# A change to a kernel

A Trainium2 kernel in raw Bass. Each change is traced through the code before it is run; then its result is given, and at the end why.

## The inputs

The reference program's inputs, by name, type and shape:

~~~text
x: float32 [4096, 256]
src: int32 [65536]
dst: int32 [65536]
edge_attr_16: float32 [65536, 16]
edge_weight: float32 [65536]
L0_gnn_vn_emb0: float32 [256]
L0_gnn_We: float32 [5, 16, 256]
L0_gnn_be: float32 [5, 256]
L0_gnn_W1: float32 [5, 256, 512]
L0_gnn_b1: float32 [5, 512]
L0_gnn_W2: float32 [5, 512, 256]
L0_gnn_b2: float32 [5, 256]
L0_gnn_bn_g: float32 [5, 256]
L0_gnn_bn_b: float32 [5, 256]
L0_gnn_bn_m: float32 [5, 256]
L0_gnn_bn_v: float32 [5, 256]
L0_gnn_Wv1: float32 [4, 256, 256]
L0_gnn_bv1: float32 [4, 256]
L0_gnn_vn_g: float32 [4, 256]
L0_gnn_vn_b: float32 [4, 256]
L0_gnn_vn_m: float32 [4, 256]
L0_gnn_vn_v: float32 [4, 256]
L0_gnn_Wv2: float32 [4, 256, 256]
L0_gnn_bv2: float32 [4, 256]
L1_gnn_W_rel: float32 [256, 256]
L1_gnn_b_rel: float32 [256]
L1_gnn_W_root: float32 [256, 256]
L1_gnn_gamma: float32 [256]
L1_gnn_beta: float32 [256]
L2_gnn_W: float32 [256, 256]
L2_gnn_att_src: float32 [8, 32]
L2_gnn_att_dst: float32 [8, 32]
L2_gnn_bias: float32 [256]
L3_gnn_W1: float32 [256, 256]
L3_gnn_b1: float32 [256]
L3_gnn_W2: float32 [256, 256]
L3_gnn_b2: float32 [256]
L3_gnn_W3: float32 [256, 256]
L3_gnn_b3: float32 [256]
~~~

## The kernel

This version passes the check below. Parts that the changes do not touch are left out, as marked.

~~~python
import numpy as np
import concourse.bass as bass
from concourse import mybir
from contextlib import ExitStack
F32 = mybir.dt.float32
I32 = mybir.dt.int32
ALU = mybir.AluOpType
ACT = mybir.ActivationFunctionType
AX = mybir.AxisListType
P = 128
N = 4096
D = 256
# ... lines 13 to 16 left out
HEADS = 8
# ... lines 18 to 28 left out
GW = D + HEADS
AW = D + HEADS + 1
RW = AW + 3
# ... lines 32 to 35 left out
def build(nc, x, src, dst, edge_attr, edge_weight, vn_emb0, We, be, W1, b1, W2, b2, bn_g, bn_b, bn_m, bn_v,
# ... lines 37 to 39 left out
    with ctx:
# ... lines 41 to 51 left out
        H = sb("H", [P, NB * D])
        AGG = sb("AGG", [P, NB * AW])
        Y = sb("Y", [P, NB * D])
# ... lines 55 to 58 left out
        S = sb("S", [P, U, P])
# ... lines 60 to 87 left out
        tab = sb("tab", [P, 2, GW])
# ... lines 89 to 93 left out
        stats = sb("stats", [P, NB, 6])
# ... lines 95 to 154 left out
        f_tab, f_stored = sem("f_tab"), sem("f_stored")
# ... lines 156 to 193 left out
        def copied(o, i):
            return nc.vector.tensor_scalar(o, i, 1.0, None, ALU.mult)
# ... lines 196 to 244 left out
        def edge_pass(kind, k, loads=None, first_work=None, first_dve=None, side=None):
            with nc.Block() as block:
# ... lines 247 to 298 left out
                def _(dve):
                    nc.vector.memset(AGG[:, :], 0.0)
# ... lines 301 to 307 left out
                    def add_sums():
                        b = nc.s_assert_within(dve.snap(last_blk), 0, NB - 1,
                                               skip_runtime_bounds_check_because="a unit's block")
                        a = AGG[:, bass.ds(b * AW, D)]
# ... lines 312 to 332 left out
        def message_pass(l, loads, loads_behind, first_work, w2, own_loads, next_be):
            Hc, Hn = (H, Y) if l % 2 == 0 else (Y, H)
            tmp = shared[:, 8 * D:9 * D]
            def block_of(t, b, pitch=D):
                return t[:, bass.ds(b * pitch, D)]
            def a_block(b):
                return nc.s_assert_within(b, 0, NB - 1, skip_runtime_bounds_check_because="a block of the octet")
            with nc.Block() as block:
# ... lines 341 to 439 left out
                def _(act):
                    nc.scalar.copy(whole(AGG, D, AW), whole(Hc)).then_inc(sums_start, 1)
# ... lines 442 to 456 left out
                    def move(n, b1, b2):
                        act.wait_ge(f_tab, n)
                        if next_be is not None:
                            act.dma_start(tables[(l + 1) % 2][bass.ds(b2 * P, P), :], tab[:, 0, 0:D]
                                          ).then_inc(f_stored, 16)
                        else:
                            act.dma_start(tab[:, 0, 0:D], x[bass.ds(b1 * P, P), :]).then_inc(f_stored, 16)
                    def norm_step(b):
                        if next_be is None:
                            k = act.snap(nn_act)
                            act.wait_ge(n_tab, k)
                            act.dma_start(tables[(l + 1) % 2][bass.ds(b * P, P), :], tab[:, 1, 0:D]
# ... lines 469 to 505 left out
                    else:
# ... lines 507 to 510 left out
                        act.dma_start(tables[(l + 1) % 2][(NB - 1) * P:NB * P, :], tab[:, 1, 0:D]
# ... lines 512 to 519 left out
                def _(dve):
# ... lines 521 to 530 left out
                    def add_sums():
                        a = block_of(AGG, last(), AW)
# ... lines 533 to 536 left out
                    def put_in(n, b):
                        dve.wait_ge(f_turned, n)
                        copied(tin[:, 0, :], block_of(AGG, b, AW)).then_inc(f_in, 1)
                    def normalise(b):
                        k = dve.snap(nn_dve)
                        hn = block_of(Hn, b)
# ... lines 543 to 545 left out
                        nc.vector.tensor_scalar(hn, hn, mv[:, 0, 0:1], rstd[:, 0:1], ALU.subtract, ALU.mult)
                        dve.drain()
                        dve.wait_ge(n_stored, k * 16)
                        copied(tab[:, 1, 0:D], hn).then_inc(n_tab, 1)
                        dve.drain()
                        dve.reg_add(nn_dve, nn_dve, 1)
                    def finish(n, b, before):
                        hn = block_of(Hn, b)
                        if next_be is None:
                            normalise(before)
                        if next_be is not None:
                            nc.vector.scalar_tensor_tensor(hn, tmp, 0.0, block_of(Hc, b), ALU.max, ALU.add)
                            dve.drain()
                            dve.wait_ge(f_stored, n * 16)
                            nc.vector.tensor_tensor(tab[:, 0, 0:D], hn, next_be[:, :], ALU.add).then_inc(f_tab, 1)
                            nc.vector.tensor_tensor(hn, hn, vn[:, :], ALU.add)
                        else:
                            nc.vector.tensor_tensor(hn, tmp, block_of(Hc, b), ALU.add)
                            dve.drain()
                            dve.wait_ge(f_stored, n * 16)
                            nc.vector.tensor_tensor(hn, hn, tab[:, 0, 0:D], ALU.add).then_inc(f_tab, 1)
                            dve.drain()
                            nc.vector.bn_stats(stats[:, 0, :], hn)
                            dve.drain()
                            nc.vector.bn_aggr(mv[:, 0, :], stats[:, 0, :]).then_inc(n_in, 1)
# ... lines 571 to 630 left out
        def conv_pass(n, k, bias, w, loads=None):
            final = n == 2
            def block_of(t, b, pitch=D):
                return t[:, bass.ds(b * pitch, D)]
            def a_block(b):
                return nc.s_assert_within(b, 0, NB - 1, skip_runtime_bounds_check_because="a block of the octet")
            with nc.Block() as block:
# ... lines 638 to 671 left out
                                    if u % 4 == 0:
                                        pe.wait_ge(onehot_ready, c + u + 4)
                                    ins = nc.tensor.matmul(psA[:, 0:D], S[:, u, :], ring[:, q, 0:D],
                                                           start=(u == 0), stop=(u == U - 1))
                                    if u == 0 and first:
                                        ins.then_inc(octet_free, 1)
                                    if u % 4 == 3:
                                        ins.then_inc(onehot_used, 4)
                                pe.reg_add(npe, npe, U)
                            unit(True)
                            with pe.If(cnt > 1):
                                with pe.Fori(1, cnt):
                                    m = pe.snap(nf_pe)
                                    unit(False)
                                    if not final:
                                        turn(m)
                                        result(m)
                                    pe.reg_add(nf_pe, nf_pe, 1)
                    if not final:
                        m = pe.snap(nf_pe)
                        turn(m)
                        result(m)
                        pe.drain()
                        pe.sem_inc(f_turned, 1)
                        pe.sem_inc(f_result, 1)
                    pe.reg_add(nf_pe, nf_pe, 2)
                @block.scalar
                def _(act):
                    nc.scalar.copy(whole(AGG, D, AW), whole(Y)).then_inc(sums_start, 1)
                    act.reg_mov(done_act[0], 0)
                    act.reg_mov(done_act[1], 0)
                    def copy(m):
                        if final:
                            act.wait_ge(f_in, m)
                            nc.scalar.activation(rstd[:, 0:1], mv[:, 0, 1:2],
                                                 ACT.Sqrt, bias=eps[:, 0:1]).then_inc(f_copied, 1)
                        else:
                            act.wait_ge(f_turned, m + 1)
                            nc.scalar.activation(tT[:, 0, :], psT[:, 0:D], ACT.Relu).then_inc(f_copied, 1)
                    def move(m, b):
                        act.wait_ge(f_tab, m)
                        act.dma_start((out if final else tables[(n + 1) % 2])[bass.ds(b * P, P), :], tab[:, 0, 0:D]
                                      ).then_inc(f_stored, 16)
                    with act.Fori(0, NG) as i:
                        for ob in range(OB):
                            lo, cnt = span_of(act, OB * i + ob)
                            next_indices(act, k, i, ob)
                            with act.If(cnt > 1):
                                with act.Fori(1, cnt) as j:
                                    m = act.snap(nf_act)
                                    copy(m)
                                    move(m, a_block(act.snap(done_act[0])))
                                    act.reg_mov(done_act[0], a_block(lo + j - 1))
                                    act.reg_add(nf_act, nf_act, 1)
                    m = act.snap(nf_act)
                    copy(m)
                    move(m, a_block(act.snap(done_act[0])))
                    if not final:
                        act.drain()
                        act.sem_inc(f_copied, 1)
                    move(m + 1, NB - 1)
                    act.reg_add(nf_act, nf_act, 2)
                    act.wait_ge(f_stored, act.snap(nf_act) * 16)
                    act.sem_inc(loads_seen, 1)
                @block.vector
                def _(dve):
                    nc.vector.memset(psA[:, 0:D], 0.0)
                    dve.reg_mov(last_blk, 0)
                    dve.reg_mov(done_dve[0], 0)
                    if final:
                        nc.vector.tensor_tensor(whole(H), whole(H), over(bias), ALU.add)
                    dve.drain()
                    dve.wait_ge(sums_start, L + n + 1)
                    def last():
                        return a_block(dve.snap(last_blk))
                    def dinv_of(b):
                        return dinv[:, bass.ds(b, 1)]
                    def add_sums():
                        a = block_of(AGG, last(), AW)
                        return nc.vector.tensor_tensor(a, a, psA[:, 0:D], ALU.add)
# ... lines 752 to 760 stand in the diff
                            dve.wait_ge(f_turned, m)
                            nc.vector.scalar_tensor_tensor(tin[:, 0, :], a, dinv_of(b), bias, ALU.mult, ALU.add
                                                           ).then_inc(f_in, 1)
                    def finish(m, b):
                        if final:
                            dve.wait_ge(f_copied, m)
# ... lines 767 to 773 stand in the diff
                            dve.wait_ge(f_result, m)
                            nc.vector.tensor_scalar(block_of(Y, b), psO[:, 0:D], dinv_of(b), None, ALU.mult
                                                    ).then_inc(f_used, 1)
                            dve.drain()
                            dve.wait_ge(f_stored, m * 16)
                            copied(tab[:, 0, 0:D], block_of(Y, b)).then_inc(f_tab, 1)
                    with dve.Fori(0, NG) as i:
                        for ob in range(OB):
                            h = OB * i + ob
                            lo, cnt = span_of(dve, h)
                            def unit(blk):
                                c = dve.snap(nd)
                                one_hots(dve, h, blk, c, 0)
                                dve.wait_ge(onehot_used, c + U)
                                dve.wait_ge(unit_added, c + U)
                                add_sums().then_inc(unit_added, U)
                                one_hots(dve, h, blk, c, 1)
                                dve.reg_add(nd, nd, U)
                            unit(lo)
                            dve.reg_mov(last_blk, lo)
                            with dve.If(cnt > 1):
                                with dve.Fori(1, cnt) as j:
                                    m = dve.snap(nf_dve)
                                    b = a_block(lo + j)
                                    unit(b)
                                    dve.drain()
                                    finish(m, a_block(dve.snap(done_dve[0])))
                                    put_in(m, last())
                                    dve.reg_mov(done_dve[0], last_blk)
                                    dve.reg_mov(last_blk, b)
                                    dve.reg_add(nf_dve, nf_dve, 1)
                                    dve.drain()
                    c = dve.snap(nd)
                    m = dve.snap(nf_dve)
                    dve.wait_ge(onehot_used, c + U)
                    dve.wait_ge(unit_added, c + U)
                    add_sums()
                    dve.drain()
                    finish(m, a_block(dve.snap(done_dve[0])))
                    dve.drain()
                    put_in(m, last())
                    finish(m + 1, last())
                    dve.drain()
                    if not final:
                        dve.sem_inc(f_in, 1)
                    dve.reg_add(nf_dve, nf_dve, 2)
        def attention_pass(k, loads):
            W = 3 * 2 * HEADS
            W2 = 2 * HEADS
            PW = 3 * HEADS + 1
            found = small[:, 0:U * W2].rearrange("p (u h) -> p u h", u=U)
            zeros = stk_f[:, 3 * U * P // 2:2 * U * P].bitcast(BF16)[:, 0:U * W]
            turnedS = [psE[:, 512 * g:512 * g + 256].bitcast(BF16) for g in range(2)]
            sT, dT = psE[:, 1024:1024 + P], psE[:, 1024 + P:1024 + 2 * P]
            runT, lastT = psE[:, 1536:1536 + P], psE[:, 1536 + P:1536 + 2 * P]
            GT, DT = GTp[:, P:2 * P], DTp[:, P:2 * P]
            AR = 2 * U
            hot_sets = [flat(t[:, :, :]).bitcast(BF16).rearrange("p (u e) -> p u e", u=U) for t in (tin, tT, tT2)]
            offsets = [small2[:, U * n:U * n + U] for n in range(3)]
            picks_b = scale_row[:, 0:MT * PW // 2].bitcast(BF16).rearrange("p (t w) -> p t w", w=PW)
            rest_f = flat(picks[:, :, :])[:, 0:P].rearrange("p (t h) -> p t h", h=HEADS)
            FLAG = 2.0 ** 126
            shift_now, shift_new, decay = vn[:, :], be_in[:, :], be_row[:, :]
            am, ad = flat(a_max[:, :, :]), flat(a_dst[:, :, :])
            def heads(t):
                return t.rearrange("p (b h) -> p b h", h=HEADS)
            def high(ap):
                halves = ap.bitcast(BF16).rearrange("p (e two) -> p e two", two=2)
                return halves[:, :, 1:2].rearrange("p e o -> p (e o)")
            def sums_bank(eng, c):
                start = nc.s_assert_within((c & U) * (512 // U), 0, 512,
                                           skip_runtime_bounds_check_because="0 or 512")
                return psAT[:, bass.ds(eng.snap(start), AW)]
            def in_range(b):
                return nc.s_assert_within(b, 0, NB - 1, skip_runtime_bounds_check_because="a block of the octet")
            def step_on(i, n):
                if isinstance(i, int):
                    return i + n
                return nc.s_assert_within(i + n, 0, NG - 1, skip_runtime_bounds_check_because="below NG") if n else i
            def ahead(i, ob, by, work):
# ... lines 854 to 865 left out
            with nc.Block() as block:
# ... lines 867 to 910 left out
                def _(pe):
# ... lines 912 to 978 left out
                    def step(i, ob, picking):
                        h = OB * i + ob
                        n = 2 * (i + 1) + ob
                        def sums(c, first, u0, u1):
                            bank = sums_bank(pe, c)
                            for u in range(u0, u1):
# ... lines 985 to 989 left out
                                ins = nc.tensor.matmul(bank, S_att[ob if first else OB][:, u, :],
                                                       ring[:, AR + U * (ob % 2) + u, 0:AW],
# ... lines 992 to 1122 left out
                def _(dve):
# ... lines 1124 to 1127 left out
                    nc.vector.tensor_copy(a_max[:, :, :], whole(AGG, HEADS, AW, D))
                    nc.vector.memset(psT[:, 0:AW], 0.0)
# ... lines 1130 to 1142 left out
                    def scan(n):
# ... lines 1144 to 1147 left out
                        with dve.If(uns > 0):
# ... lines 1149 to 1151 left out
                            with dve.Fori(1, P) as s:
                                nc.vector.tensor_tensor(pen[:, :], DT, DTp[:, bass.ds(P - s, P)], ALU.is_equal)
                                dve.drain()
                                nc.vector.tensor_scalar(pen[:, :], pen[:, :], 1.0, BIG, ALU.subtract, ALU.mult)
# ... lines 1156 to 1162 left out
                                nc.vector.tensor_tensor(last[:, :], last[:, :], pen[:, :], ALU.mult)
                                dve.drain()
                        with dve.Else():
# ... lines 1166 to 1168 left out
                            nc.vector.tensor_scalar(pen[:, :], pen[:, :], -BIG, None, ALU.mult)
# ... lines 1170 to 1172 left out
                        nc.vector.tensor_tensor(run[:, :], run[:, :], last[:, :], ALU.mult).then_inc(runs_ready, 1)
                        number(n + 1)
                    def split_picks(n):
# ... lines 1176 to 1179 left out
                        nc.vector.tensor_scalar(picks_b[:, :, PW - 1:PW],
                                                lastT.rearrange("p (t h) -> p t h", h=HEADS)[:, :, 0:1],
                                                FLAG, None, ALU.mult)
# ... lines 1183 to 1219 left out
                    def new_shift():
                        nc.vector.tensor_tensor(shift_new, am, ad, ALU.add)
                        dve.drain()
                        nc.vector.scalar_tensor_tensor(shift_new, shift_new, 0.2, shift_new, ALU.mult, ALU.max)
# ... lines 1224 to 1229 left out
                    def rescale(i):
# ... lines 1231 to 1235 left out
                        def unit(b, first):
                            f = decay[:, bass.ds(b * HEADS, HEADS)]
                            a = AGG[:, bass.ds(b * AW, D)].rearrange("p (h c) -> p h c", h=HEADS)
                            nc.vector.tensor_tensor(a, a, f.unsqueeze(2).to_broadcast([P, HEADS, C]), ALU.mult)
                            a = AGG[:, bass.ds(b * AW + D, HEADS)]
                            nc.vector.tensor_tensor(a, a, f, ALU.mult)
                        units(dve, lo, count, unit)
                        dve.drain()
                    def add_sums():
# ... lines 1245 to 1247 left out
                        a = AGG[:, bass.ds(in_range(dve.snap(last_blk)) * AW, AW)]
# ... lines 1249 to 1267 left out
                    def exponents(i, ob):
# ... lines 1269 to 1276 left out
                        nc.vector.scalar_tensor_tensor(al[:, :, :], al[:, :, :], 0.2, al[:, :, :],
                                                       ALU.mult, ALU.max)
# ... lines 1279 to 1281 left out
                    def step(i, ob, picking):
# ... lines 1283 to 1285 left out
                        for g in range(2):
                            r = row_slots(ob)[:, 4 * g:4 * g + 4, :]
                            hv = r[:, :, 0:D].rearrange("p u (h c) -> p u h c", h=HEADS)
                            nc.vector.tensor_tensor(
                                hv, hv, r[:, :, D:GW].unsqueeze(3).to_broadcast([P, 4, HEADS, C]),
                                ALU.mult).then_inc(weighed, 4)
# ... lines 1292 to 1326 left out
                    nc.vector.memset(whole(AGG, HEADS, AW, D), 1.0)
                    nc.vector.memset(whole(AGG, 1, AW, GW), 0.0)
                    nc.vector.tensor_tensor(shift_now, am, ad, ALU.add)
                    dve.drain()
                    nc.vector.scalar_tensor_tensor(shift_now, shift_now, 0.2, shift_now, ALU.mult, ALU.max)
# ... lines 1332 to 1482 left out
        with nc.Block() as block:
            @block.sync
            def _(sp):
# ... lines 1486 to 1489 left out
                sp.dma_start(AGG[:, 0:NO * P].rearrange("p (h v) -> p h v", v=P),
# ... lines 1491 to 1521 left out
            def _(act):
# ... lines 1523 to 1525 left out
                for c in range(4):
                    act.dma_start(whole(H)[:, 8 * c:8 * c + 8, :],
                                  x.rearrange("(b p) f -> p b f", p=P)[:, 8 * c:8 * c + 8, :]).then_inc(x_in[c], 16)
            @block.vector
            def _(dve):
# ... lines 1531 to 1539 left out
                nc.vector.memset(ring[:, :, AW - 1:RW], 1.0)
# ... lines 1541 to 1576 left out
        on_vector([
# ... lines 1578 to 1587 left out
            lambda: nc.vector.tensor_scalar(mixed, last_of, -1.0, NB - 1.0, ALU.mult, ALU.add),
            lambda: nc.vector.scalar_tensor_tensor(last_of, mixed, flag, last_of, ALU.mult, ALU.add),
            lambda: nc.vector.scalar_tensor_tensor(mixed, first_of, flag, first_of, ALU.mult, ALU.subtract),
            lambda: nc.vector.tensor_tensor(last_of, last_of, mixed, ALU.add),
            lambda: nc.vector.tensor_scalar_add(last_of, last_of, 1.0),
            lambda: nc.vector.scalar_tensor_tensor(mixed, last_of, float(NB), mixed, ALU.mult, ALU.subtract),
# ... lines 1594 to 1663 left out
        with nc.Block() as block:
# ... lines 1665 to 1670 left out
            def _(dve):
# ... lines 1672 to 1676 left out
                for c in range(4):
                    dve.wait_ge(x_in[c], 16)
                    nc.vector.tensor_tensor(blocks(Y, c), blocks(H, c), over(be_row[:, :], 8), ALU.add
                                            ).then_inc(table_made, 1)
                dve.wait_ge(features_in, 16)
                for hp in range(NO // 2):
                    if hp % 8 == 4:
                        nc.vector.tensor_tensor(blocks(H, hp // 8), blocks(H, hp // 8), over(vn[:, :], 8), ALU.add)
                    ea = AGG[:, 2 * P * hp:2 * P * hp + 2 * P]
# ... lines 1686 to 1733 left out
            def _(sp):
# ... lines 1735 to 1738 left out
                for c in range(4):
                    sp.wait_ge(table_made, c + 1)
                    sp.dma_start(node_view[:, 8 * c:8 * c + 8, :], whole(Y)[:, 8 * c:8 * c + 8, :]
# ... lines 1742 to 1753 left out
        def layer(l, last_layer):
# ... lines 1755 to 1764 left out
            def first_pe(pe):
                if not last_layer:
                    now = H if l % 2 == 0 else Y
# ... lines 1768 to 1792 left out
            def first_dve(dve):
# ... lines 1794 to 1799 left out
                chain(lambda: nc.vector.tensor_copy(ab, we_rep[:, :]),
# ... lines 1801 to 1803 left out
                      lambda: nc.vector.tensor_scalar(a, ab, wpart[:, 0:1], None, ALU.mult),
                      lambda: nc.vector.scalar_tensor_tensor(a, bb, wpart[:, 1:2], a, ALU.mult, ALU.add))
                nc.vector.scalar_tensor_tensor(we_stk[:, :], c, wpart[:, 2:3], a, ALU.mult, ALU.add
                                               ).then_inc(we_split, 1)
                dve.wait_ge(roots, l + 1)
                chain(lambda: nc.vector.reciprocal(rows[:, 0, :], rows[:, 0, :]),
                      lambda: nc.vector.tensor_tensor(scale_row[:, :], rows[:, 0, :], rows[:, 1, :], ALU.mult),
                      lambda: nc.vector.tensor_tensor(bias_row[:, :], rows[:, 4, :], rows[:, 2, :], ALU.subtract),
                      lambda: nc.vector.tensor_tensor(bias_row[:, :], bias_row[:, :], scale_row[:, :], ALU.mult),
                      lambda: nc.vector.tensor_tensor(bias_row[:, :], bias_row[:, :], rows[:, 3, :], ALU.add),
                      lambda: nc.vector.tensor_tensor(w2[:, :, :], w2[:, :, :], over(scale_row[:, :], 4), ALU.mult))
                if last_layer:
                    return
                chain(lambda: nc.vector.reciprocal(vrows[:, 0, :], vrows[:, 0, :]),
                      lambda: nc.vector.tensor_tensor(scale_row[:, :], vrows[:, 0, :], vrows[:, 1, :], ALU.mult),
                      lambda: nc.vector.tensor_tensor(vrows[:, 2, :], vrows[:, 4, :], vrows[:, 2, :], ALU.subtract),
                      lambda: nc.vector.tensor_tensor(vrows[:, 2, :], vrows[:, 2, :], scale_row[:, :], ALU.mult),
# ... lines 1821 to 1824 left out
                nc.vector.tensor_scalar(vtT, psT[:, 0:D], 1.0, None, ALU.mult).then_inc(vn_dve, 1)
                dve.wait_ge(vn_pe, VPE * l + 3)
                chain(lambda: nc.vector.tensor_tensor(vtin, psO[:, 0:D], scale_row[:, :], ALU.mult),
# ... lines 1828 to 1830 left out
                nc.vector.tensor_scalar(vtT, psT[:, 0:D], 1.0, None, ALU.mult).then_inc(vn_dve, 1)
# ... lines 1832 to 1839 left out
        def block_stats(b):
            return nc.vector.bn_stats(flat(stats[:, :, :])[:, bass.ds(b * 6, 6)] if not isinstance(b, int)
                                      else stats[:, b, :], blk(AGG, b, D, AW))
# ... lines 1843 to 1851 left out
        def layer_norm(store=None, t=AGG, pitch=AW):
# ... lines 1853 to 1855 left out
            with nc.Block() as block:
                @block.vector
                def _(dve):
                    for b in range(NB):
                        ins = nc.vector.bn_aggr(mv[:, b, :], stats[:, b, :])
# ... lines 1861 to 1864 left out
                    nc.vector.scalar_tensor_tensor(shift[:, :], mv[:, :, 0:1].rearrange("p b o -> p (b o)"), -1.0,
                                                   rstd[:, :], ALU.mult, ALU.mult)
                    dve.drain().then_inc(norm_ready, 1)
                    for b in range(0, NB, 2):
                        nc.vector.tensor_scalar(H[:, D * b:D * b + D], t[:, pitch * b:pitch * b + D],
                                                mv[:, b, 0:1], rstd[:, b:b + 1], ALU.subtract, ALU.mult
                                                ).then_inc(norm_done, 1)
                @block.scalar
                def _(act):
# ... lines 1874 to 1877 left out
                    for b in range(1, NB, 2):
                        nc.scalar.activation(H[:, D * b:D * b + D], t[:, pitch * b:pitch * b + D], ACT.Identity,
# ... lines 1880 to 1882 left out
                def _(sp):
                    if store:
                        for c in range(4):
# ... lines 1886 to 1888 left out
                            sp.dma_start(store[:, b:b + NB // 4, :], whole(H)[:, b:b + NB // 4, :]
# ... lines 1890 to 1917 left out
        H, Y = Y, H
# ... lines 1919 to 1957 left out
        def root_start(act):
            for t in (root_copied, root_done, root_used):
                act.sem_inc(t, 1)
            nc.scalar.copy(flat(tin[:, :, :]), H[:, 0:2 * D]).then_inc(root_in, 1)
# ... lines 1962 to 1979 left out
        def root_act(act, i, ob):
# ... lines 1981 to 1984 left out
            if ob == 3:
                nc.scalar.copy(flat(tin[:, :, :]), pair(H, i + 1)).then_inc(root_in, 1)
        def root_dve(dve, i, ob):
            if ob == 3:
                dve.wait_ge(root_done, i + 2)
                nc.vector.tensor_tensor(pair(Y, i).rearrange("p (b f) -> p b f", f=D),
# ... lines 1991 to 1995 left out
        def pre_second(dve, b, q):
            return copied(tin[:, q, :], blk(AGG, b, D, AW))
        def to_agg(dve, b, q):
            return nc.vector.tensor_tensor(blk(AGG, b, D, AW), result_of(q), blk(Y, b), ALU.add)
        node_phase(0, pre_second, to_agg, sum_rows=lambda b: blk(AGG, b, D, AW))
# ... lines 2001 to 2003 left out
        def sums(b0, b1):
            return rows_of(AGG, b0, b1, AW)
        on_vector([lambda: nc.vector.tensor_scalar(scale_row[:, :], psA[:, 0:D], 1.0 / N, None, ALU.mult)])
# ... lines 2007 to 2009 left out
        with nc.Block() as block:
            @block.vector
            def _(dve):
# ... lines 2013 to 2016 left out
                for r, scores in ((0, D), (1, D + HEADS)):
                    nc.vector.tensor_tensor(prod, hT[:, :, 0:D], att_rows[:, r:r + 1, :].to_broadcast([P, 2, D]),
                                            ALU.mult)
# ... lines 2020 to 2030 left out
            def _(act):
                for g in range(NB // GRP):
# ... lines 2033 to 2036 left out
                    nc.scalar.activation(rows_of(Y, GRP * g, GRP * g + GRP), sums(GRP * g, GRP * g + GRP), ACT.Square
                                         ).then_inc(squared, 1)
            @block.tensor
            def _(pe):
                for b in range(NB):
                    if b % GRP == 0:
                        pe.wait_ge(squared, b // GRP + 1)
                    nc.tensor.matmul(psV[:, 0:D], ones[:, :], Y[:, D * b:D * b + D],
# ... lines 2045 to 2047 left out
        on_vector([lambda: nc.vector.reciprocal(scale_row[:, :], scale_row[:, :]),
                   lambda: nc.vector.tensor_tensor(scale_row[:, :], scale_row[:, :], rows[:, 0, :], ALU.mult)])
        def relu(e, b0, b1):
            return e.tensor_scalar(sums(b0, b1), sums(b0, b1), 0.0, None, ALU.max)
        def add_h(e, b0, b1):
            return e.tensor_tensor(sums(b0, b1), sums(b0, b1), rows_of(H, b0, b1), ALU.add)
        def relu_add(e, b0, b1):
            if e is nc.vector:
                return e.scalar_tensor_tensor(sums(b0, b1), sums(b0, b1), 0.0, rows_of(H, b0, b1), ALU.max, ALU.add)
# ... lines 2057 to 2059 left out
        on_both(lambda e, b0, b1: e.tensor_tensor(sums(b0, b1), sums(b0, b1), over(scale_row[:, :], b1 - b0),
                                                  ALU.mult),
# ... lines 2062 to 2064 left out
        def pre_h(dve, b, q):
            return copied(tin[:, q, :], blk(H, b))
        def post_att(dve, b, q):
            r = result_of(q, GW + HEADS)
            nc.vector.tensor_copy(blk(flat(a_dst[:, :, :]), b, HEADS, HEADS), r[:, GW:GW + HEADS])
            return copied(blk(AGG, b, GW, AW), r[:, 0:GW])
        def store_att(sp, b, q):
            t = att_table[bass.ds(b * P, P), :] if not isinstance(b, int) else att_table[b * P:b * P + P, :]
            return sp.dma_start(t, blk(AGG, b, GW, AW))
# ... lines 2074 to 2078 left out
        den, count = whole(AGG, HEADS, AW, D), whole(AGG, 1, AW, GW)
# ... lines 2080 to 2084 left out
        def weigh_rows(e, b0, b1):
            r = sums(b0, b1).rearrange("p b (h c) -> p b h c", h=HEADS)
            return e.tensor_tensor(r, r, inverse[:, b0:b1, :].unsqueeze(3).to_broadcast([P, b1 - b0, HEADS, C]),
                                   ALU.mult)
# ... lines 2089 to 2096 left out
        def post_conv(dve, b, q):
            return nc.vector.tensor_scalar(blk(Y, b), result_of(q), dv(b), None, ALU.mult)
        def table_conv(pool, b, q):
            return nc.gpsimd.tensor_copy(tab[:, q, 0:D], blk(Y, b))
        def store_conv(sp, b, q):
            return sp.dma_start(node_rows(b), tab[:, q, 0:D])
# ... lines 2103 to 2126 left out
~~~

## The check

Each version is built for the chip and then run in the instruction-level simulator with its race detector on. The run must end, and the outputs must be finite and agree with the reference within bounds. A version can fail by a data race, a semaphore race, a deadlock, NaN or inf, wrong values, a read of memory that it has not written, or a refusal by the build. The simulator fills memory that was never written with NaN and refuses most reads of bytes that still belong to an earlier tile.

## Change 1, to the kernel above

~~~diff
--- before.py
+++ after.py
@@ -752,9 +752,10 @@
                     def put_in(m, b):
                         a = block_of(AGG, b, AW)
                         if final:
-                            nc.vector.scalar_tensor_tensor(a, a, dinv_of(b), block_of(H, b), ALU.mult, ALU.add)
+                            y = block_of(Y, b)
+                            nc.vector.scalar_tensor_tensor(y, a, dinv_of(b), block_of(H, b), ALU.mult, ALU.add)
                             dve.drain()
-                            nc.vector.bn_stats(stats[:, 0, :], a)
+                            nc.vector.bn_stats(stats[:, 0, :], y)
                             dve.drain()
                             nc.vector.bn_aggr(mv[:, 0, :], stats[:, 0, :]).then_inc(f_in, 1)
                         else:
@@ -767,7 +768,7 @@
                             nc.vector.reciprocal(rstd[:, 0:1], rstd[:, 0:1])
                             dve.drain()
                             dve.wait_ge(f_stored, m * 16)
-                            nc.vector.tensor_scalar(tab[:, 0, 0:D], block_of(AGG, b, AW),
+                            nc.vector.tensor_scalar(tab[:, 0, 0:D], block_of(Y, b),
                                                     mv[:, 0, 0:1], rstd[:, 0:1],
                                                     ALU.subtract, ALU.mult).then_inc(f_tab, 1)
                         else:
~~~

### Trace

1. Hunk 1, `put_in`, `final` branch: a new name `y = block_of(Y, b)`. The `scalar_tensor_tensor` output moves from `a` (AGG block b, pitch AW = 265) to `y` (Y block b, pitch 256). `bn_stats` reads `y`. Hunk 2, `finish`, `final` branch: the `tensor_scalar` input moves from `block_of(AGG, b, AW)` to `block_of(Y, b)`. No semaphore, drain, PSUM bank or allocation changes. The non-final branches are untouched.

2. Shapes and bounds. `Y` is `[P, NB * D]` with N/P = 32 blocks, so block 31 covers columns 7936 to 8191, the end of the tensor. `b` comes through `a_block`, bounded 0 to NB - 1. Output and both tensor inputs are 256 wide in SBUF on partition 0. The two tensor inputs, AGG and H, are the same as before. `dinv_of(b)` remains a `[P, 1]` scalar. The operands are legal for VectorE.

3. Does an earlier reader of Y still need it? ScalarE starts with `nc.scalar.copy(whole(AGG, D, AW), whole(Y)).then_inc(sums_start, 1)`, which reads all of Y. VectorE runs `dve.wait_ge(sums_start, L + n + 1)` before its Fori, and every `put_in` is after that wait. The increment sits on the copy itself, and the Trainium skill (PSUM page) says that engine-attached updates fire on completion. The write after read is ordered.

4. Could a store still read Y? `move` sends `tab[:, 0, 0:D]`, not Y, and `store_conv` also reads `tab`. The printed ScalarE code of this pass uses Y only in the opening copy. The printed PE matmul reads `S` and `ring`. Lines 638 to 671 are left out and are not guessed at.

5. First pair of calls, with nf at m. Register `done_dve[0]` is 0 and `last_blk` is `lo`, the octet's first block, 0 for the first octet. `finish(m, 0)` precedes any `put_in`. What does it read? Y block 0 now holds the preceding convolution's output, which was written as `tensor_scalar(block_of(Y, b), psO...)` and has just been copied to AGG. The bytes are written and finite. The result goes to `tab`, then to `out` block 0, as a placeholder. Previously the placeholder came from AGG block 0.

6. Is that placeholder replaced? `put_in(m, 0)` makes block 0's real values, and `done_dve` becomes 0. The next call, `finish(m+1, 0)`, writes `tab`, and ScalarE moves it to block `done_act`, again 0, under the next `f_tab` value. `finish` waits for `f_stored >= m * 16`, an unchanged rule. The final `out` block 0 is therefore the real one.

7. Write after read in the first trip: `finish(m, 0)` reads Y block 0, and `put_in(m, 0)` follows with a write of Y block 0 and no drain between. Can the write overtake the read? Both are VectorE instructions streaming the same 256 elements in the same order; the skill calls that queue strict FIFO, and its stale case is a read after a write, not this direction. The later writer reaches each element behind the earlier reader. The pair has the same shape as the former AGG pair.

8. Middle trip, with done = 4, last = 5, b = 6. `finish` reads Y block 4, written in the preceding trip, with two drains inside `put_in` and another at the trip's end. `put_in` reads AGG block 5, completed by `add_sums()` and the `dve.drain()` before `finish`, then writes Y block 5. The first drain separates that write from `bn_stats(..., y)`. The second separates statistics from `bn_aggr`. The rows and statistics belong to the same block.

9. Tail: `put_in(m, last())`, then `finish(m + 1, last())` with no drain between. Is Y block 31 visible? The Y write has two drains behind it before `bn_aggr`. `finish` waits for `f_copied` at m + 1, which ScalarE can raise only after `f_in` from that `bn_aggr`. The mean, rstd and Y read are all ordered.

10. Does anything rely on normalised input remaining in AGG? In the final branch AGG block `last` is used by `add_sums` before its `put_in`, and, where later octets do not return to it, never again in this pass: `last_blk` moves on immediately. Printed `finish` was its other reader, and it moved with the write. The later `H, Y = Y, H` rebinding affects the closure's every use alike: the opening copy, `put_in` and `finish` all resolve the same Y in one call.

11. Values: the expression AGG * dinv + H is unchanged, and so is the statistics formula. Only its destination differs. The riskiest new access is the write to Y against ScalarE's whole-tensor read, closed by `dve.wait_ge(sums_start, L + n + 1)`. No printed line leads to a failure, so a pass is forecast.

Verdict before the run: it passes the check (chance of passing: 95 in 100).

### Result

The version failed with a data race.

~~~text
RaceCondition: Single-core race (core 0)
WRITE(H) without proper synchronization with prior op READ(H) which is DVE instruction #8752, but this WRITE is only synchronized with DVE instructions through #8751.
Prior Instruction I-28073 : DVE TensorScalarPtr out=[dt.float32@tab_set:[[528, 128], [1, 256]]] in=[dt.float32@H_set:R[DVE_tmp_28078][[8192, 128], [1, 256]], dt.float32@mv_set:[[64, 128], [1, 1]], dt.float32@rstd_set:[[32, 128], [1, 1]]] op0=AluOpType.subtract reverse0=False op1=AluOpType.mult reverse1=False apply_transpose=False is_tensor_scalar_addr=False is_scalar_tensor_tensor=False is_tensor_tensor_scan=False negate_second_output=False  update:S[f_tab]++1
Current Instruction I-28088 : DVE TensorScalarPtr out=[dt.float32@H_set:R[DVE_tmp_28086][[8192, 128], [1, 256]]] in=[dt.float32@AGG_set:R[DVE_tmp_28093][[8480, 128], [1, 256]], dt.float32@dinv_set:R[DVE_tmp_28097][[32, 128], [1, 1]], dt.float32@Y_set:R[DVE_tmp_28099][[8192, 128], [1, 256]]] op0=AluOpType.mult reverse0=False op1=AluOpType.add reverse1=False apply_transpose=False is_tensor_scalar_addr=False is_scalar_tensor_tensor=True is_tensor_tensor_scan=False negate_second_output=False 
~~~

## Trying a fix

READ belongs to I-28073, DVE #8752: the `tensor_scalar` of `finish`, normalising into `tab`. WRITE belongs to I-28088, the `scalar_tensor_tensor` of `put_in`, synchronized only through #8751. The message's `H_set` is the tensor that `Y` names after `H, Y = Y, H`. In the first trip with `cnt > 1`, `done_dve[0]` is 0 and `last_blk` is 0 if the first octet starts at block 0, as is likely. `finish` reads block 0, then `put_in` overwrites it with no drain between. Hunk 1's output `y` set this off. Step 7 saw the pair but let queue order stand for completion. A repair must make the read complete before the write. The tail already has `dve.drain()` between these calls; only the loop lacks it. The non-final `put_in` writes `tin`, so it has no such pair.

~~~diff
--- before.py
+++ after.py
@@ -800,4 +800,5 @@
                                     dve.drain()
                                     finish(m, a_block(dve.snap(done_dve[0])))
+                                    dve.drain()
                                     put_in(m, last())
                                     dve.reg_mov(done_dve[0], last_blk)
~~~

The added drain completes the `tensor_scalar` read of `Y` before `put_in` writes the same block, in every trip, and matches the tail. It changes no semaphore count and no allocation, and waits only for earlier VectorE work, so it should add no deadlock. The reads of `Y` in the next trip already follow drains. The remaining risk is an access to `Y` in a left-out line that this first fault hid; it weighs little. Chance of passing: 93 in 100.

The patched version passed the check.

The run confirms that a drain between `finish` and `put_in` in the loop satisfies the check; the patched version was not run on a chip. The patch cures the ordering fault and keeps the whole change. It also drains between the two calls in the non-final passes, where `put_in` writes `tin`; a drain under `if final:` would spare them. That the first octet starts at block 0 rests on the left-out `span_of`.

## Why change 1 failed

The deciding rule comes from the message: program order on VectorE does not order a write after an earlier read. Before the change the same undrained sequence ran on AGG, and no printed wait or drain protected it. Its write was in place, `(a, a, ...)`; likely the instruction's own read replaced the earlier read in the checker's record, which no run shows.

Only the checker appears to object. Where both registers hold 0, the block that `finish` reads gives only a placeholder, stored to `out` block 0 and later replaced there by the real values. The drain therefore orders a pair whose order should not change the final output. In later trips the printed register moves give different blocks, such as 4 and 5. The measured stale case that step 7 cites is a read after a write, which is the other direction. Neither version was run on a chip.

The trace in hindsight. Step 7 reached the exact pair and closed it wrongly: "The later writer reaches each element behind the earlier reader." Strict FIFO was taken as completion order, and the two streams were assumed to walk alike. The Trainium skill's VectorE page says an fp32 `tensor_scalar` from SBUF to SBUF can use both ports, which read two halves at once, so "in the same order" was unsupported. The step also closed on "the same shape as the former AGG pair", although the old write was in place and the new one only writes Y.

The tail's drain between the two calls was a printed warning. Step 11 named the whole-tensor copy as the riskiest access, which was ordered, and overlooked this one. The placeholder argument in steps 5 and 6 bears on harm to the output, not on the checker's ordering rule.

To carry over. When a VectorE write is given another buffer, look between the last earlier VectorE read of the same bytes and the new write for a drain, or for a wait that shows that read complete; queue order alone does not satisfy this race detector.
